# A change to a kernel

A Trainium2 kernel in Tile for eight cores. Each change is traced through the code before it is run; then its result is given, and at the end why.

## The reference

~~~python
import numpy as np
import jax
import jax.numpy as jnp
def _softmax(x, axis=-1):
    return jax.nn.softmax(x, axis=axis)
def _gelu(x):
    return jax.nn.gelu(x, approximate=True)
def _silu(x):
    return jax.nn.silu(x)
def _sigmoid(x):
    return jax.nn.sigmoid(x)
def _layernorm(x, axis=-1, eps=1e-05):
    m = jnp.mean(x, axis=axis, keepdims=True)
    v = jnp.var(x, axis=axis, keepdims=True)
    return (x - m) / jnp.sqrt(v + eps)
def _scatter_add(tgt, idx, src, axis=0):
    return tgt.at[idx].add(src)
def _segment_sum(src, seg, n):
    return jax.ops.segment_sum(src, seg, n)
kernel_name = 'mk_prb_d1_jaxref_r8_41c45a'
def setup_float32(seed: int=0):
    np.random.seed(seed)
    _w = jnp.asarray
    def _L0_attn_setup():
        import jax, jax.numpy as jnp
        import numpy as np
        D_MODEL = 128
        NUM_HEADS = 16
        HEAD_DIM = D_MODEL // NUM_HEADS
        BATCH = 64
        SEQ = 64
        def _rope(x):
            B, S, D = x.shape
            half = D // 2
            inv_freq = 1.0 / 10000.0 ** (jnp.arange(half, dtype=jnp.float32) / half)
            ang = jnp.arange(S, dtype=jnp.float32)[:, None] * inv_freq[None, :]
            cos, sin = (jnp.cos(ang), jnp.sin(ang))
            xe, xo = (x[..., 0::2], x[..., 1::2])
            out_e = xe * cos - xo * sin
            out_o = xe * sin + xo * cos
            return jnp.stack([out_e, out_o], axis=-1).reshape(B, S, D)
        key = jax.random.key(0)
        ks = jax.random.split(key, 9)
        s = 1.0 / np.sqrt(D_MODEL)
        return {'x': jax.random.normal(ks[0], (BATCH, SEQ, D_MODEL), dtype=jnp.float32), 'Wq': jax.random.normal(ks[1], (D_MODEL, D_MODEL), dtype=jnp.float32) * s, 'bq': jax.random.normal(ks[2], (D_MODEL,), dtype=jnp.float32) * s, 'Wk': jax.random.normal(ks[3], (D_MODEL, D_MODEL), dtype=jnp.float32) * s, 'bk': jax.random.normal(ks[4], (D_MODEL,), dtype=jnp.float32) * s, 'Wv': jax.random.normal(ks[5], (D_MODEL, D_MODEL), dtype=jnp.float32) * s, 'bv': jax.random.normal(ks[6], (D_MODEL,), dtype=jnp.float32) * s, 'Wo': jax.random.normal(ks[7], (D_MODEL, D_MODEL), dtype=jnp.float32) * s, 'bo': jax.random.normal(ks[8], (D_MODEL,), dtype=jnp.float32) * s}
    _L0_attn_in = _L0_attn_setup()
    def _L0_ffn_setup():
        import jax, jax.numpy as jnp
        import numpy as np
        FP8_MAX = 448.0
        def quant_fp8(x):
            amax = jnp.max(jnp.abs(x)).astype(jnp.float32)
            scale = jnp.minimum(FP8_MAX / jnp.maximum(amax, 1e-12), FP8_MAX)
            x_fp8 = jnp.clip(x * scale, -FP8_MAX, FP8_MAX).astype(jnp.float8_e4m3fn)
            return (x_fp8, 1.0 / scale)
        key = jax.random.key(0)
        k1, k2, k3 = jax.random.split(key, 3)
        B, S, IN, OUT = (4, 1024, 128, 128)
        input = jax.random.normal(k1, (B, S, IN), dtype=jnp.float32)
        bound = 1.0 / np.sqrt(IN)
        weight = jax.random.uniform(k2, (OUT, IN), dtype=jnp.float32, minval=-bound, maxval=bound)
        bias = jax.random.uniform(k3, (OUT,), dtype=jnp.float32, minval=-bound, maxval=bound)
        return {'input': input, 'weight': weight, 'bias': bias}
    _L0_ffn_in = _L0_ffn_setup()
    _d = {'L0_attn_x': _L0_attn_in['x'], 'L0_attn_Wq': _L0_attn_in['Wq'], 'L0_attn_bq': _L0_attn_in['bq'], 'L0_attn_Wk': _L0_attn_in['Wk'], 'L0_attn_bk': _L0_attn_in['bk'], 'L0_attn_Wv': _L0_attn_in['Wv'], 'L0_attn_bv': _L0_attn_in['bv'], 'L0_attn_Wo': _L0_attn_in['Wo'], 'L0_attn_bo': _L0_attn_in['bo'], 'L0_ffn_weight': _L0_ffn_in['weight'], 'L0_ffn_bias': _L0_ffn_in['bias']}
    _x0 = _d['L0_attn_x']
    _d['L0_attn_x'] = jax.random.normal(jax.random.fold_in(jax.random.key(0), 1), (32, 256, 128), dtype=_x0.dtype)
    del _x0
    return _d
def reference_float32(L0_attn_x, L0_attn_Wq, L0_attn_bq, L0_attn_Wk, L0_attn_bk, L0_attn_Wv, L0_attn_bv, L0_attn_Wo, L0_attn_bo, L0_ffn_weight, L0_ffn_bias):
    def _L0_attn_ref(x, Wq, bq, Wk, bk, Wv, bv, Wo, bo):
        import jax, jax.numpy as jnp
        import numpy as np
        D_MODEL = 128
        NUM_HEADS = 16
        HEAD_DIM = D_MODEL // NUM_HEADS
        BATCH = 64
        SEQ = 64
        def _rope(x):
            B, S, D = x.shape
            half = D // 2
            inv_freq = 1.0 / 10000.0 ** (jnp.arange(half, dtype=jnp.float32) / half)
            ang = jnp.arange(S, dtype=jnp.float32)[:, None] * inv_freq[None, :]
            cos, sin = (jnp.cos(ang), jnp.sin(ang))
            xe, xo = (x[..., 0::2], x[..., 1::2])
            out_e = xe * cos - xo * sin
            out_o = xe * sin + xo * cos
            return jnp.stack([out_e, out_o], axis=-1).reshape(B, S, D)
        B, S, D = x.shape
        q = _rope(x @ Wq.T + bq)
        k = _rope(x @ Wk.T + bk)
        v = x @ Wv.T + bv
        q = q.reshape(B, S, NUM_HEADS, HEAD_DIM).transpose(0, 2, 1, 3)
        k = k.reshape(B, S, NUM_HEADS, HEAD_DIM).transpose(0, 2, 1, 3)
        v = v.reshape(B, S, NUM_HEADS, HEAD_DIM).transpose(0, 2, 1, 3)
        scale = 1.0 / np.sqrt(HEAD_DIM)
        scores = jnp.einsum('bhqd,bhkd->bhqk', q, k) * scale
        attn = jax.nn.softmax(scores, axis=-1)
        vals = jnp.einsum('bhqk,bhkd->bhqd', attn, v)
        vals = vals.transpose(0, 2, 1, 3).reshape(B, S, D)
        return vals @ Wo.T + bo
    def _L0_ffn_ref(input, weight, bias):
        import jax, jax.numpy as jnp
        import numpy as np
        FP8_MAX = 448.0
        def quant_fp8(x):
            amax = jnp.max(jnp.abs(x)).astype(jnp.float32)
            scale = jnp.minimum(FP8_MAX / jnp.maximum(amax, 1e-12), FP8_MAX)
            x_fp8 = jnp.clip(x * scale, -FP8_MAX, FP8_MAX).astype(jnp.float8_e4m3fn)
            return (x_fp8, 1.0 / scale)
        prev_shape = input.shape
        x2d = input.reshape(-1, weight.shape[1])
        w_fp8, w_scale = quant_fp8(weight)
        x_fp8, x_scale = quant_fp8(x2d)
        acc = jnp.matmul(x_fp8.astype(jnp.float32), w_fp8.astype(jnp.float32).T)
        out2d = (acc * (x_scale * w_scale) + bias).astype(jnp.bfloat16)
        out = out2d.reshape(*prev_shape[:-1], weight.shape[0]).astype(input.dtype)
        return out
    x = L0_attn_x
    xn = _layernorm(x, axis=-1)
    x = x + _L0_attn_ref(xn, L0_attn_Wq, L0_attn_bq, L0_attn_Wk, L0_attn_bk, L0_attn_Wv, L0_attn_bv, L0_attn_Wo, L0_attn_bo) + _L0_ffn_ref(xn, L0_ffn_weight, L0_ffn_bias)
    return x
_drawn_inputs = setup_float32
def setup_float32(seed=0):
    import zlib
    import numpy as np
    out = dict(_drawn_inputs(seed))
    spreads = {}
    factors = {'L0_attn_bq': 6.245, 'L0_attn_bk': 8.0}
    for name, (base, spread) in spreads.items():
        noise = np.random.default_rng([zlib.crc32(name.encode()), seed]).standard_normal(out[name].shape)
        drawn = base * np.exp(spread * noise) if base else spread * noise
        out[name] = jnp.asarray(drawn.astype(out[name].dtype))
    for name, factor in factors.items():
        out[name] = (out[name] * factor).astype(out[name].dtype)
    return out
def setup_inputs():
    return {k: jnp.asarray(v).astype(jnp.bfloat16) for k, v in setup_float32(0).items()}
def reference(**inputs):
    out = reference_float32(**{k: v.astype(jnp.float32) for k, v in inputs.items()})
    return jax.tree.map(lambda v: v.astype(jnp.bfloat16), out)
~~~

## The kernel

This version passes the check below.

~~~python
import numpy as np
import concourse.bass as bass
import concourse.tile as tile
from concourse import mybir
from concourse.libnrt import (
    PhysicalAddress,
    get_dma_mask_from_physical,
    logical_to_physical_core_id,
)
DT = mybir.dt
AF = mybir.ActivationFunctionType
ALU = mybir.AluOpType
AX = mybir.AxisListType
ENG = mybir.EngineType
BF = DT.bfloat16
F32 = DT.float32
NB = 4
H = 16
VW = 10
SAFE = 1e18
EXP_SCALE = float(1.0 / np.sqrt(8.0))
VELT = float(2**20)
SUBN = float(1.5 * 2**14)
FMAX = 448.0
HOT = {2: 2, 4: 2, 5: 2, 6: 1, 9: 1, 10: 3, 11: 2, 12: 1, 13: 1, 14: 2, 15: 2, 16: 1, 17: 2, 18: 1, 19: 1, 20: 2, 21: 2}
def input_shard_spec():
    return {"L0_attn_x": (("core_a", "core_b", "hbm"), None, None)}
def _tables():
    import ml_dtypes
    d = np.arange(128)
    inv = 1.0 / 10000.0 ** ((d // 2).astype(np.float64) / 64.0)
    col = np.arange(256)
    pos = 2 * (col % 128) + col // 128
    ang = pos[None, :] * inv[:, None]
    sign = np.where(d % 2 == 0, -1.0, 1.0)[:, None]
    rope = np.stack([np.cos(ang), np.sin(ang) * sign], axis=1)
    ident = np.eye(128)
    perm = ident[:, d ^ 1]
    eye = np.concatenate([ident, perm], axis=1)
    mask = np.stack([((d % 32) // 8 == j) for j in range(4)], axis=1)
    bf = ml_dtypes.bfloat16
    return rope.astype(bf), eye.astype(bf), mask.astype(bf)
def kernel(tc, ins, outs):
    nc = tc.nc
    x = ins["L0_attn_x"]
    out = outs[0]
    rope_np, eye_np, mask_np = _tables()
    rope_d = nc.inline_tensor(np.concatenate([rope_np.reshape(128, 512), mask_np], axis=1), name="ropetab")
    eye_d = nc.inline_tensor(eye_np, name="eyetab")
    from contextlib import ExitStack
    with ExitStack() as es:
        cp = es.enter_context(tc.tile_pool(name="const", bufs=1))
        wk = es.enter_context(tc.tile_pool(name="work", bufs=2))
        pb = es.enter_context(tc.tile_pool(name="probs", bufs=6))
        ps_s = es.enter_context(tc.tile_pool(name="ps_s", bufs=2, space=bass.MemoryType.PSUM))
        ps_o = es.enter_context(tc.tile_pool(name="ps_o", bufs=1, space=bass.MemoryType.PSUM))
        ps_w = es.enter_context(tc.tile_pool(name="ps_w", bufs=1, space=bass.MemoryType.PSUM))
        every = cp.tile([1, 8], F32, name="every")
        flags = cp.tile([1, 8], F32, name="flags")
        recvx = cp.tile([128, 8, 1024], BF, name="recvx")
        recv = [cp.tile([128, 8, 256], BF, name=f"recv{b}") for b in range(NB)]
        with tc.collective(
            replica_groups=[list(range(8))],
            shared_outs=[every[:], flags[:], recvx[:]] + [r[:] for r in recv],
            sems=3 + NB,
        ) as cc:
            fallback = _body(tc, nc, ins, x, out, rope_d, eye_d, cp, wk, pb, ps_s, ps_o, ps_w, every, flags, recvx, recv, cc)
        fallback()
def _body(tc, nc, ins, x, out, rope_d, eye_d, cp, wk, pb, ps_s, ps_o, ps_w, every, flags, recvx, recv, cc):
    xt = cp.tile([128, NB, 2, 128], BF, name="xt")
    xv = x[:, :, :].rearrange("b (p i) d -> b p (i d)", i=2)
    eye = cp.tile([128, 256], BF, name="eye")
    ropem = cp.tile([128, 516], BF, name="ropem")
    wq = cp.tile([128, 128], BF, name="wq")
    wkk = cp.tile([128, 128], BF, name="wkk")
    wv = cp.tile([128, 128], BF, name="wv")
    wo = cp.tile([128, 128], BF, name="wo")
    wf = cp.tile([128, 128], BF, name="wf")
    bl = cp.tile([128, 4, 128], BF, name="bl")
    rb = cp.tile([128, 128], BF, name="rb")
    bvc = cp.tile([128, 1], BF, name="bvc")
    ones = cp.tile([128, 256], BF, name="ones")
    onef = cp.tile([1, 128], F32, name="onef")
    eps = cp.tile([128, 1], F32, name="eps")
    wT = cp.tile([128, 4, 128], BF, name="wT")
    wT2 = cp.tile([128, 2, 128], BF, name="wT2")
    st6 = cp.tile([128, NB * 2, 6], F32, name="st6")
    mv = cp.tile([128, NB * 2, 2], F32, name="mv")
    lnv = cp.tile([128, NB * 2], F32, name="lnv")
    rstd = cp.tile([128, NB * 2], F32, name="rstd")
    xn = cp.tile([128, NB * 2, 128], BF, name="xn")
    xT = cp.tile([128, NB, 256], BF, name="xT")
    qk = cp.tile([128, NB, 2, 256], BF, name="qk")
    qm = cp.tile([128, NB, 4, 256], BF, name="qm")
    vp = [cp.tile([128, 2, 544], BF, name=f"vp{b}") for b in range(NB)]
    onez = cp.tile([128, 160], BF, name="onez")
    amx = cp.tile([128, 2], F32, name="amx")
    ams = cp.tile([1, 2], F32, name="ams")
    scl = cp.tile([128, 8], F32, name="scl")
    wfq = cp.tile([128, 128], BF, name="wfq")
    wfT = cp.tile([128, 128], BF, name="wfT")
    wfb = cp.tile([128, 128], BF, name="wfb")
    fsc = cp.tile([128, 1], F32, name="fsc")
    xqT = cp.tile([128, NB, 256], BF, name="xqT")
    xb = cp.tile([128, NB, 2, 128], F32, name="xb")
    rz = cp.tile([128, NB, 256], F32, name="rz")
    lz = cp.tile([128, 256], F32, name="lz")
    zero = cp.tile([128, 1], F32, name="zero")
    outt = [cp.tile([128, 2, 128], BF, name=f"outt{b}") for b in range(NB)]
    warm = cp.tile([128, 256], BF, name="warm")
    row = cp.tile([1, 2], F32, name="row")
    bvb = cp.tile([128, 128], BF, name="bvb")
    bb = cp.tile([128, 1, 128], F32, name="bb")
    chk = cp.tile([128, NB], F32, name="chk")
    chkf = cp.tile([1, 1], F32, name="chkf")
    fl = cp.tile([1, 8], F32, name="fl")
    fls = cp.tile([1, 1], F32, name="fls")
    ok = cp.tile([1, 1], DT.int32, name="ok")
    onec = cp.tile([128, 1], F32, name="onec")
    def swap_bias():
        for m in range(2):
            sw = bl[0:1, 2:4, :].rearrange("p q (a two) -> p q a two", two=2)
            st = bl[0:1, 0:2, :].rearrange("p q (a two) -> p q a two", two=2)
            nc.gpsimd.tensor_copy(sw[:, :, :, m], st[:, :, :, 1 - m])
    nc.vector.memset(bl[:].rearrange("p a c -> p (a c)").bitcast(F32), 0.0)
    nc.sync.dma_start(out=xt[:, 0, :, :].rearrange("p i d -> p (i d)"), in_=xv[0])
    nc.sync.dma_start(out=eye[:], in_=eye_d[:, :])
    nc.sync.dma_start(out=wq[:], in_=ins["L0_attn_Wq"][:, :])
    nc.sync.dma_start(out=wkk[:], in_=ins["L0_attn_Wk"][:, :])
    nc.sync.dma_start(out=xt[:, 1, :, :].rearrange("p i d -> p (i d)"), in_=xv[1])
    nc.sync.dma_start(out=ropem[:], in_=rope_d[:, :])
    nc.sync.dma_start(out=wv[:], in_=ins["L0_attn_Wv"][:, :])
    nc.sync.dma_start(out=wo[:], in_=ins["L0_attn_Wo"][:, :])
    nc.sync.dma_start(out=xt[:, 2:NB, :, :].rearrange("p b i d -> p b (i d)"), in_=xv[2:NB].rearrange("b p c -> p b c"))
    nc.sync.dma_start(out=wf[:], in_=ins["L0_ffn_weight"][:, :])
    nc.vector.memset(warm[:], 1.0)
    nc.vector.memset(onec[:], 1.0)
    nc.vector.memset(eps[:], 1e-5)
    nc.vector.memset(onef[:], 1.0)
    nc.vector.memset(zero[:], 0.0)
    for b in range(2, NB):
        nc.gpsimd.memset(vp[b][:].rearrange("p k c -> p (k c)").bitcast(F32), 0.0)
    nc.gpsimd.dma_start(out=bl[0:1, 0, :], in_=ins["L0_attn_bq"][:].rearrange("(a d) -> a d", a=1))
    nc.gpsimd.dma_start(out=bl[0:1, 1, :], in_=ins["L0_attn_bk"][:].rearrange("(a d) -> a d", a=1))
    nc.gpsimd.memset(ones[:], 1.0)
    swap_bias()
    nc.gpsimd.memset(onez[:], 0.0)
    nc.gpsimd.memset(onez[:].rearrange("p (j c) -> p j c", c=40)[:, :, 0:8], 1.0)
    nc.gpsimd.memset(rb[:], 0.0)
    nc.gpsimd.dma_start(out=rb[0:1, :], in_=ins["L0_attn_bo"][:].rearrange("(a d) -> a d", a=1))
    nc.gpsimd.dma_start(out=rb[1:2, :], in_=ins["L0_ffn_bias"][:].rearrange("(a d) -> a d", a=1))
    nc.gpsimd.dma_start(out=bvc[:], in_=ins["L0_attn_bv"][:].rearrange("(p a) -> p a", a=1))
    ident = eye[:, 0:128]
    perm = eye[:, 128:256]
    cosb = ropem[:, 0:256].unsqueeze(1).broadcast_to([128, 2, 256])
    sinb = ropem[:, 256:512].unsqueeze(1).broadcast_to([128, 2, 256])
    mask = ropem[:, 512:516]
    nc.gpsimd.tensor_copy(bvb[:], bvc[:].broadcast_to([128, 128]))
    nc.gpsimd.memset(fl[:], 0.0)
    xt2 = xt[:].rearrange("p b i d -> p (b i d)")
    def arms():
        for arm in tc.SwitchCoreId([ENG.Pool, ENG.SP], n=256):
            rank = arm.logical % 8
            node = arm.node_id_4 & 1
            dst = logical_to_physical_core_id(arm.logical - rank, node, trn_type="TRN2")
            inc = 0
            for r in range(1, 8):
                src = logical_to_physical_core_id(arm.logical - rank + r, node, trn_type="TRN2")
                inc += bin(get_dma_mask_from_physical(src, dst)).count("1")
            def send(o, i, sem):
                pa = PhysicalAddress.from_phys(dst)
                cc.remote_dma(
                    o, i, remote_sem=cc.sems[sem], pid=pa.pnc, routing_id=pa.rid,
                    dma_engine_mask=get_dma_mask_from_physical(arm.pa.phys, dst),
                )
            yield rank, inc, send
    for rank, inc, send in arms():
        if rank == 0:
            nc.gpsimd.tensor_copy(recvx[:, 0, :], xt2)
        else:
            send(recvx[:, rank, :], xt2, 2 + NB)
    def pw_tile():
        return ps_w.tile([128, 512], F32, name="pw")
    def stats_dve(t0, t1):
        for t in range(t0, t1):
            nc.vector.bn_stats(st6[:, t, :], xt[:, t // 2, t % 2, :])
        for t in range(t0, t1):
            nc.vector.bn_aggr(mv[:, t, :], st6[:, t, :])
    def stats_act(t0, t1):
        nc.scalar.activation(lnv[:, t0:t1], mv[:, t0:t1, 1], AF.Ln, bias=eps[:])
        nc.scalar.activation(rstd[:, t0:t1], lnv[:, t0:t1], AF.Exp, scale=-0.5)
    def norm(dst, t):
        nc.vector.tensor_scalar(dst[:, t, :], xt[:, t // 2, t % 2, :], mv[:, t, 0:1], rstd[:, t : t + 1], ALU.subtract, ALU.mult)
    st = {}
    def tr_x(key, pw, bs):
        st[key] = pw
        for q, b in enumerate(bs):
            for i in range(2):
                nc.tensor.transpose(pw[:, 128 * q + 64 * i : 128 * q + 64 * i + 64].bitcast(BF), xn[:, 2 * b + i, :], ident)
    def ev_x(key, bs):
        nc.vector.tensor_copy(xT[:, bs[0] : bs[0] + len(bs), :].rearrange("p b c -> p (b c)"), st[key][:, 0 : 128 * len(bs)].bitcast(BF))
    def bias_mm(w, p=None, hot=0):
        st["p", w] = p = pw_tile() if p is None else p
        heat(p, hot)
        for z in range(2):
            nc.tensor.matmul(p[:, z * 256 : (z + 1) * 256], lhsT=bl[:, w + z, :], rhs=ones[:], start=z == 0, stop=False, skip_group_check=True)
    def proj_mm(b, w):
        p = st["p", w]
        for z in range(2):
            nc.tensor.matmul(p[:, z * 256 : (z + 1) * 256], lhsT=wT[:, w + z, :], rhs=xT[:, b, :], start=False, stop=True, skip_group_check=True)
    def rope_mul(w):
        st["t", w] = t = wk.tile([128, 2, 256], BF, name=f"t{w}")
        nc.vector.tensor_tensor(t[:], st["p", w][:].rearrange("p (z c) -> p z c", z=2), cosb if w == 0 else sinb, ALU.mult)
    def rope_add(b):
        nc.vector.tensor_tensor(qk[:, b], st["t", 0][:], st["t", 2][:], ALU.add)
    def qmask(b, j):
        nc.vector.tensor_scalar(qm[:, b, j, :], qk[:, b, 0, :], mask[:, j : j + 1], None, ALU.mult)
    def v_mm(b, pv=None):
        st["v"] = pv = pw_tile() if pv is None else pv
        for kt in range(2):
            nc.tensor.matmul(pv[:, kt * 128 : (kt + 1) * 128], lhsT=xT[:, b, kt * 128 : (kt + 1) * 128], rhs=wT2[:, 0, :], start=True, stop=True)
    def v_ev(b):
        dst = vp[b][:].rearrange("p k (j c) -> p k j c", c=136)[:, :, :, 0:128].rearrange("p k j (g w) -> p k j g w", w=32)[:, :, :, :, 0:8]
        nc.vector.tensor_copy(dst, st["v"][:, 0:256].rearrange("p (k g j d) -> p k j g d", k=2, g=4, j=4))
    def heat(pw, k=1, n=256):
        for _ in range(k):
            nc.tensor.matmul(pw[:, 512 - n : 512], lhsT=warm[:, 0:128], rhs=warm[:, 0:n], start=True, stop=True, skip_group_check=True)
    def split(k):
        b, r = divmod(k, 16)
        return b, r // 4, r % 4
    def s_mm(n):
        heads = list(range(3 * n, min(3 * n + 3, 64)))
        st["s", n] = s = ps_s.tile([128, 3, 512], F32, name="s")
        heat(s[:, 2], HOT.get(n, 0))
        for kt in range(2):
            for hh, k in enumerate(heads):
                b, j, g = split(k)
                r = 32 * g
                nc.tensor.matmul(s[:, hh, kt * 256 : kt * 256 + 256], lhsT=qk[r : r + 32, b, 1, kt * 128 : (kt + 1) * 128], rhs=qm[r : r + 32, b, j, :], start=True, stop=True)
    def s_exp(n):
        nh = min(3, 64 - 3 * n)
        p = pb.tile([128, 3, 512], BF, name="p")
        nc.scalar.activation(p[:, 0:nh, :], st.pop(("s", n))[:, 0:nh, :], AF.Exp, scale=EXP_SCALE)
        st["P", n] = p
    def pv(m, gs=range(4)):
        b, j, _ = split(4 * m)
        if j == 0 and b > 0 and gs[0] == 0:
            st["o", b] = ps_o.tile([128, 512], F32, name="o")
        o = st["o", b]
        for kt in range(2):
            for z in range(2):
                for g in gs:
                    n, hh = divmod(4 * m + g, 3)
                    w = onez[:, 32 * j : 32 * j + 32] if z else vp[b][:, kt, j * 128 + 32 * g : j * 128 + 32 * g + 32]
                    nc.tensor.matmul(
                        o[32 * g : 32 * g + 32, 256 * z : 256 * z + 256],
                        lhsT=w,
                        rhs=st["P", n][:, hh, kt * 256 : kt * 256 + 256],
                        start=j == 0 and kt == 0 and z == 0,
                        stop=j == 3 and kt == 1,
                        skip_group_check=True,
                        tile_position=(0, 32 * g),
                    )
    def amax_dve():
        nc.vector.tensor_reduce(amx[:, 0:1], xn[:].rearrange("p t d -> p (t d)"), AX.X, ALU.max, apply_absolute_value=True)
    def exchange():
        nc.gpsimd.tensor_reduce(ams[:], amx[:], AX.C, ALU.max)
        cc.remote_dma_broadcast_einops(every[:], ams[0:1, 0:1], remote_sem=cc.sems[0], repeat="R p f -> S p (R f)")
        cc.wait_inc(cc.sems[0], 16, acquire=[every[:]])
    def scale_row():
        nc.vector.tensor_reduce(row[:, 0:1], every[:], AX.X, ALU.max)
        nc.vector.tensor_copy(row[:, 1:2], ams[:, 1:2])
    def scale_mm():
        st["sc"] = st["v"][:, 256:258]
        nc.tensor.matmul(st["sc"][:, 0:2], lhsT=onef[:], rhs=row[:], start=True, stop=True)
    def scales():
        nc.vector.tensor_scalar(scl[:, 0:2], st["sc"][:, 0:2], 1e-12, None, ALU.max)
        nc.vector.reciprocal(scl[:, 2:4], scl[:, 0:2])
        nc.vector.tensor_scalar(scl[:, 0:2], scl[:, 2:4], FMAX, FMAX, ALU.mult, ALU.min)
        nc.vector.tensor_scalar(scl[:, 2:4], scl[:, 0:2], VELT, None, ALU.mult)
        nc.vector.reciprocal(scl[:, 4:6], scl[:, 0:2])
        nc.vector.tensor_tensor(fsc[:], scl[:, 4:5], scl[:, 5:6], ALU.mult)
    def tr_w():
        nc.tensor.transpose(st["bb"][:, 128:192].bitcast(BF), wf[:], ident)
    def ev_w():
        nc.vector.tensor_copy(wfb[:], st["bb"][:, 128:192].bitcast(BF))
    def quant(dst, src, n, k, tag, eng):
        d = wk.tile([128, n], F32, name=f"d{tag}")
        h = wk.tile([128, n], BF, name=f"h{tag}")
        r = wk.tile([128, n], BF, name=f"r{tag}")
        nc.vector.tensor_scalar(d[:], src, scl[:, k : k + 1], VELT - 1.0, ALU.mult, ALU.mult)
        nc.vector.scalar_tensor_tensor(h[:], src, scl[:, k + 2 : k + 3], d[:], ALU.mult, ALU.subtract)
        eng.tensor_scalar(r[:], h[:], SUBN, SUBN, ALU.add, ALU.subtract)
        eng.tensor_scalar(dst, r[:], -FMAX, FMAX, ALU.max, ALU.min)
    def quant_w():
        quant(wfq[:], wfb[:], 128, 1, "w", nc.vector)
        nc.vector.tensor_scalar(wfT[:], wfq[:], fsc[:], None, ALU.mult)
    def quant_x(b, eng):
        quant(xqT[:, b, :], xT[:, b, :], 256, 0, "x", eng)
    def bias_pe():
        st["bb"] = pw = pw_tile()
        nc.tensor.matmul(pw[:, 0:128], lhsT=bvb[:], rhs=wT2[:, 1, :], start=True, stop=False)
        nc.tensor.matmul(pw[:, 0:128], lhsT=ones[:, 0:128], rhs=rb[:], start=False, stop=True)
    def bias_ev():
        nc.vector.tensor_copy(bb[:, 0, :], st["bb"][:, 0:128])
        for b in range(NB):
            nc.gpsimd.tensor_tensor(xb[:, b], xt[:, b], bb[:].broadcast_to([128, 2, 128]), ALU.add)
    def fin_cp(b):
        st["oc", b] = oc = wk.tile([128, 512], F32, name="oc")
        nc.vector.tensor_copy(oc[:], st["o", b][:])
    def fin_ln(b, src=None):
        z = st["oc", b][:, 256:512] if src is None else src
        nc.scalar.activation(lz[:], z, AF.Ln)
    def fin_ex(b):
        nc.scalar.activation(rz[:, b, :], lz[:], AF.Exp, scale=-1.0)
    def fin_rc(b):
        nc.vector.reciprocal(rz[:, b, :], st["oc", b][:, 256:512])
    def fin_mul(b, src=None):
        st["vT", b] = vT = wk.tile([128, 256], BF, name="vT")
        o = st["oc", b][:, 0:256] if src is None else src
        nc.vector.tensor_tensor(vT[:], o, rz[:, b, :], ALU.mult)
    def fin_chk(b, src=None):
        z = st["oc", b][:, 256:512] if src is None else src
        t = wk.tile([128, 256], F32, name="ck")
        nc.vector.scalar_tensor_tensor(t[:], z, 1.0, rz[:, b, :], ALU.mult, ALU.add, accum_out=chk[:, b : b + 1])
    def chk_sum():
        c = pw_tile()
        nc.tensor.matmul(c[0:1, 0:NB], lhsT=onec[:], rhs=chk[:], start=True, stop=True)
        nc.vector.tensor_reduce(chkf[:], c[0:1, 0:NB], AX.X, ALU.add)
    def fin_f(b):
        st["f", b] = pw_tile()
        for i in range(2):
            nc.tensor.matmul(st["f", b][:, 128 * i : 128 * i + 128], lhsT=xqT[:, b, 128 * i : 128 * i + 128], rhs=wfT[:], start=i == 0, stop=False, skip_group_check=True)
    def fin_w(b):
        for i in range(2):
            nc.tensor.matmul(st["f", b][:, 128 * i : 128 * i + 128], lhsT=st["vT", b][:, 128 * i : 128 * i + 128], rhs=wT2[:, 1, :], start=False, stop=True, skip_group_check=True)
    def fin_o(b):
        nc.vector.tensor_tensor(outt[b][:].rearrange("p i d -> p (i d)"), st["f", b][:, 0:256], xb[:, b].rearrange("p i d -> p (i d)"), ALU.add)
    with tc.manual_schedule(engines={ENG.PE, ENG.DVE, ENG.Activation}):
        nc.scalar.preload_act_table_set("natural_log_exp_and_others")
        for b in range(2):
            nc.scalar.copy(vp[b][:].rearrange("p k c -> p (k c)").bitcast(F32), zero[:].broadcast_to([128, 544]))
        sa = ps_s.tile([128, 3, 512], F32, name="s")
        sb = ps_s.tile([128, 3, 512], F32, name="s")
        hp = ps_o.tile([128, 512], F32, name="o")
        heat(hp, 11)
        stats_dve(0, 2)
        stats_act(0, 2)
        tpv = sa[:, 0, 0:256].bitcast(BF).rearrange("p (a c) -> p a c", a=4)
        nc.tensor.transpose(tpv[:, 0, :], wq[:], ident)
        nc.tensor.transpose(tpv[:, 2, :], wq[:], perm)
        heat(hp, 1, 192)
        nc.tensor.transpose(tpv[:, 1, :], wkk[:], ident)
        nc.tensor.transpose(tpv[:, 3, :], wkk[:], perm)
        heat(hp, 3, 192)
        norm(xn, 0)
        norm(xn, 1)
        nc.scalar.copy(wT[:, 0:2, :], tpv[:, 0:2, :])
        nc.scalar.copy(wT[:, 2:4, :], tpv[:, 2:4, :])
        px = pw_tile()
        tr_x("x0", px, [0])
        bias_mm(0, sb[:, 0], 0)
        ev_x("x0", [0])
        proj_mm(0, 0)
        bias_mm(2, None, 0)
        proj_mm(0, 2)
        heat(hp, 12)
        stats_dve(2, 4)
        rope_mul(0)
        stats_act(2, 4)
        rope_mul(2)
        rope_add(0)
        qmask(0, 0)
        qmask(0, 1)
        s_mm(0)
        s_exp(0)
        s_mm(1)
        s_exp(1)
        norm(xn, 2)
        norm(xn, 3)
        tp2 = st["o", 0] = ps_o.tile([128, 512], F32, name="o")
        tp2v = tp2[:, 128:256].bitcast(BF).rearrange("p (a c) -> p a c", a=2)
        nc.tensor.transpose(tp2v[:, 0, :], wv[:], ident)
        nc.tensor.transpose(tp2v[:, 1, :], wo[:], ident)
        tr_x("x1", tp2, [1])
        bias_mm(0, None, 2)
        ev_x("x1", [1])
        nc.vector.tensor_copy(wT2[:], tp2v)
        qmask(0, 2)
        proj_mm(1, 0)
        v_mm(0, tp2[:, 256:512])
        rope_mul(0)
        v_ev(0)
        qmask(0, 3)
        bg = {n: [] for n in range(40)}
        L = lambda f, *a: (lambda: f(*a))
        def at(n, *fs):
            bg[n] += fs
        pre = {n: [] for n in range(40)}
        def pe(n, *fs):
            pre[n] += fs
        def prep(b, s):
            pe(s, L(bias_mm, 0), L(proj_mm, b, 0))
            at(s, L(rope_mul, 0))
            pe(s + 1, L(bias_mm, 2), L(proj_mm, b, 2))
            at(s + 1, L(rope_mul, 2), L(rope_add, b), L(qmask, b, 0))
            pe(s + 2, L(v_mm, b))
        pe(0, L(bias_mm, 2), L(proj_mm, 1, 2))
        at(0, L(rope_mul, 2), L(rope_add, 1), L(qmask, 1, 0), L(qmask, 1, 1))
        at(1, L(v_mm, 1), L(qmask, 1, 2), L(qmask, 1, 3), L(v_ev, 1))
        at(1, L(stats_dve, 4, 8))
        at(2, L(stats_act, 4, 8))
        at(3, L(norm, xn, 4), L(norm, xn, 5), L(norm, xn, 6), L(norm, xn, 7))
        at(4, lambda: tr_x("x2", pw_tile(), [2, 3]), L(ev_x, "x2", [2, 3]))
        at(6, L(fin_cp, 0))
        prep(2, 5)
        at(7, L(fin_ln, 0), L(qmask, 2, 1), L(v_ev, 2), L(qmask, 2, 2), L(qmask, 2, 3))
        pe(8, L(bias_pe), L(tr_w))
        at(8, L(fin_ex, 0), lambda: nc.vector.tensor_reduce(amx[:, 1:2], wf[:], AX.X, ALU.max, apply_absolute_value=True), L(amax_dve), L(exchange), L(ev_w), L(bias_ev))
        at(9, L(fin_mul, 0), L(fin_chk, 0))
        prep(3, 9)
        at(10, L(scale_row))
        pe(11, L(scale_mm))
        at(11, L(fin_cp, 1), L(qmask, 3, 1), L(scales), L(v_ev, 3), L(qmask, 3, 2))
        at(12, L(qmask, 3, 3), L(quant_w), L(quant_x, 0, nc.gpsimd), L(quant_x, 1, nc.gpsimd))
        at(13, L(fin_rc, 1))
        at(14, L(quant_x, 2, nc.gpsimd), L(fin_mul, 1), L(fin_chk, 1))
        pe(15, L(fin_f, 0), L(fin_w, 0))
        at(15, L(fin_o, 0))
        at(16, L(fin_cp, 2), L(quant_x, 3, nc.gpsimd))
        pe(17, L(fin_f, 1), L(fin_w, 1))
        at(17, L(fin_rc, 2), L(fin_o, 1))
        at(18, L(fin_mul, 2), L(fin_chk, 2))
        at(19, L(fin_f, 2), L(fin_w, 2), L(fin_o, 2))
        at(20, L(fin_f, 3))
        NU = 22
        for n in range(NU):
            if n + 2 < NU:
                s_mm(n + 2)
            for f in pre[n]:
                f()
            for m in range(16):
                if (4 * m + 3) // 3 == n and m < 15:
                    pv(m)
            if n == 20:
                pv(15, range(0, 3))
            if n == 21:
                pv(15, range(3, 4))
            if n + 2 < NU:
                s_exp(n + 2)
            for f in bg[n]:
                f()
        fin_ln(3, st["o", 3][:, 256:512])
        fin_ex(3)
        fin_mul(3, st["o", 3][:, 0:256])
        fin_w(3)
        fin_o(3)
        fin_chk(3, st["o", 3][:, 256:512])
        chk_sum()
    ov = out[:, :, :].rearrange("(r b) (p i) d -> b p r (i d)", b=NB, i=2)
    for rank, inc, send in arms():
        if rank == 0:
            for b in range(NB):
                nc.sync.dma_start(out=ov[b][:, 0, :], in_=outt[b][:].rearrange("p i d -> p (i d)"))
                cc.wait_inc(cc.sems[1 + b], inc, acquire=[recv[b][:]])
                nc.sync.dma_start(out=ov[b][:, 1:8, :], in_=recv[b][:, 1:8, :])
            cc.wait_inc(cc.sems[1 + NB], inc, acquire=[flags[:]])
            nc.gpsimd.tensor_copy(fl[:, 1:8], flags[:, 1:8])
            nc.gpsimd.tensor_copy(fl[:, 0:1], chkf[:])
            cc.wait_inc(cc.sems[2 + NB], inc, acquire=[recvx[:]])
        else:
            for b in range(NB):
                send(recv[b][:, rank, :], outt[b][:].rearrange("p i d -> p (i d)"), 1 + b)
            send(flags[0:1, rank : rank + 1], chkf[:], 1 + NB)
    nc.vector.tensor_reduce(fls[:], fl[:], AX.X, ALU.add)
    nc.vector.tensor_scalar(ok[:], fls[:], SAFE, None, ALU.is_le)
    def guarded(i):
        xf = wk.tile([128, 2, 128], BF, name="xf")
        xfv = xf[:].rearrange("p i d -> p (i d)")
        nc.sync.dma_start(out=xfv, in_=recvx[:].rearrange("p r c -> p (r c)")[:, bass.ds(i * 256, 256)])
        s6 = wk.tile([128, 2, 6], F32, name="g6")
        mvf = wk.tile([128, 2, 2], F32, name="gmv")
        rs = wk.tile([128, 2], F32, name="grs")
        xnf = wk.tile([128, 2, 128], BF, name="gxn")
        for t in range(2):
            nc.vector.bn_stats(s6[:, t, :], xf[:, t, :])
            nc.vector.bn_aggr(mvf[:, t, :], s6[:, t, :])
        nc.scalar.activation(rs[:], mvf[:, :, 1], AF.Ln, bias=eps[:])
        nc.scalar.activation(rs[:], rs[:], AF.Exp, scale=-0.5)
        for t in range(2):
            nc.vector.tensor_scalar(xnf[:, t, :], xf[:, t, :], mvf[:, t, 0:1], rs[:, t : t + 1], ALU.subtract, ALU.mult)
        pt = pw_tile()
        for t in range(2):
            nc.tensor.transpose(pt[:, 64 * t : 64 * t + 64].bitcast(BF), xnf[:, t, :], ident)
        nc.vector.tensor_copy(xT[:, 0, :], pt[:, 0:128].bitcast(BF))
        for w in (0, 2):
            bias_mm(w)
            proj_mm(0, w)
            rope_mul(w)
        rope_add(0)
        for j in range(4):
            qmask(0, j)
        v_mm(0)
        v_ev(0)
        quant_x(0, nc.vector)
        o = ps_o.tile([128, 512], F32, name="o")
        for k in range(16):
            j, g = divmod(k, 4)
            r = 32 * g
            s = ps_s.tile([128, 3, 512], F32, name="s")
            mx = wk.tile([128, 2], F32, name="gmx")
            zz = wk.tile([128, 2], F32, name="gz")
            p = wk.tile([128, 512], F32, name="gp")
            pn = wk.tile([128, 512], BF, name="gpn")
            pT = wk.tile([128, 512], BF, name="gpT")
            for t in range(2):
                nc.tensor.matmul(s[:, 0, t * 256 : t * 256 + 256], lhsT=qm[r : r + 32, 0, j, t * 128 : t * 128 + 128], rhs=qk[r : r + 32, 0, 1, :], start=True, stop=True)
            nc.vector.tensor_reduce(mx[:], s[:, 0, :].rearrange("p (t c) -> p t c", t=2), AX.X, ALU.max)
            nc.vector.tensor_scalar(mx[:], mx[:], -EXP_SCALE, None, ALU.mult)
            for t in range(2):
                nc.scalar.activation(p[:, t * 256 : t * 256 + 256], s[:, 0, t * 256 : t * 256 + 256], AF.Exp, bias=mx[:, t : t + 1], scale=EXP_SCALE, accum_out=zz[:, t : t + 1])
            nc.vector.reciprocal(zz[:], zz[:])
            for t in range(2):
                nc.vector.tensor_scalar(pn[:, t * 256 : t * 256 + 256], p[:, t * 256 : t * 256 + 256], zz[:, t : t + 1], None, ALU.mult)
            for kt in range(2):
                for t in range(2):
                    c = 64 * (2 * kt + t)
                    nc.tensor.transpose(s[:, 1, c : c + 64].bitcast(BF), pn[:, t * 256 + kt * 128 : t * 256 + kt * 128 + 128], ident)
            nc.vector.tensor_copy(pT[:], s[:, 1, 0:256].bitcast(BF))
            for kt in range(2):
                nc.tensor.matmul(o[r : r + 32, 0:256], lhsT=vp[0][:, kt, j * 128 + r : j * 128 + r + 32], rhs=pT[:, kt * 256 : kt * 256 + 256], start=j == 0 and kt == 0, stop=j == 3 and kt == 1, skip_group_check=True, tile_position=(0, r))
        st["vT", 0] = vT = wk.tile([128, 256], BF, name="vT")
        nc.vector.tensor_copy(vT[:], o[:, 0:256])
        fin_f(0)
        fin_w(0)
        of = wk.tile([128, 2, 128], BF, name="gof")
        t = wk.tile([128, 2, 128], F32, name="gt")
        nc.vector.tensor_tensor(t[:], xf[:], bb[:].broadcast_to([128, 2, 128]), ALU.add)
        nc.vector.tensor_tensor(of[:].rearrange("p i d -> p (i d)"), st["f", 0][:, 0:256], t[:].rearrange("p i d -> p (i d)"), ALU.add)
        nc.sync.dma_start(out=out[:, :, :].rearrange("b (p i) d -> b p (i d)", i=2)[bass.ds(i, 1)].rearrange("b p c -> p (b c)"), in_=of[:].rearrange("p i d -> p (i d)"))
    def fallback():
        v = nc.values_load(ok[0:1, 0:1], min_val=0, max_val=1)
        with tc.If(v == 0):
            with tc.For_i(0, 8 * NB, 1) as i:
                guarded(i)
    return fallback
~~~

## The check

Each version is built for the chip and then run in the instruction-level simulator with its race detector on. The run must end, and the outputs must be finite and agree with the reference within bounds. A version can fail by a data race, a semaphore race, a deadlock, NaN or inf, wrong values, a read of memory that it has not written, or a refusal by the build. The simulator fills memory that was never written with NaN and refuses most reads of bytes that still belong to an earlier tile. Tile gives a tile its slot at its first write; tiles of one tag take their slots in the order in which the code first writes them, while other ready work may be reordered; a deadlock over slots is found when the kernel is built. The race detector takes semaphore waits and drains, with what follows from them, as order. Queue order serves between TensorE's matmuls and transposes, except in the row-tile case below; on another engine it does not order a compute instruction's write after an earlier compute instruction's read, whatever the distance. It also counts as data races, when nothing orders them, two engines on one PSUM bank and 32-partition quadrant, reads included; two matmuls from different row tiles of one tiling mode into one bank and quadrant; and two Pool instructions in which different Q7 cores both read or both write the same 16 partitions, the cores being counted from each operand's start partition. A wait on an engine's compute instruction covers its earlier compute instructions. Most reads of SBUF or PSUM bytes last written under another tensor's name are refused, padding included.

## Change 1, to the kernel above

~~~diff
--- before.py
+++ after.py
@@ -55,7 +55,7 @@
         ps_s = es.enter_context(tc.tile_pool(name="ps_s", bufs=2, space=bass.MemoryType.PSUM))
         ps_o = es.enter_context(tc.tile_pool(name="ps_o", bufs=1, space=bass.MemoryType.PSUM))
         ps_w = es.enter_context(tc.tile_pool(name="ps_w", bufs=1, space=bass.MemoryType.PSUM))
-        every = cp.tile([1, 8], F32, name="every")
+        every = cp.tile([1, 16], F32, name="every")
         flags = cp.tile([1, 8], F32, name="flags")
         recvx = cp.tile([128, 8, 1024], BF, name="recvx")
         recv = [cp.tile([128, 8, 256], BF, name=f"recv{b}") for b in range(NB)]
@@ -83,7 +83,7 @@
     onef = cp.tile([1, 128], F32, name="onef")
     eps = cp.tile([128, 1], F32, name="eps")
     wT = cp.tile([128, 4, 128], BF, name="wT")
-    wT2 = cp.tile([128, 2, 128], BF, name="wT2")
+    wT2 = cp.tile([128, 3, 128], BF, name="wT2")
     st6 = cp.tile([128, NB * 2, 6], F32, name="st6")
     mv = cp.tile([128, NB * 2, 2], F32, name="mv")
     lnv = cp.tile([128, NB * 2], F32, name="lnv")
@@ -94,12 +94,13 @@
     qm = cp.tile([128, NB, 4, 256], BF, name="qm")
     vp = [cp.tile([128, 2, 544], BF, name=f"vp{b}") for b in range(NB)]
     onez = cp.tile([128, 160], BF, name="onez")
-    amx = cp.tile([128, 2], F32, name="amx")
-    ams = cp.tile([1, 2], F32, name="ams")
+    amx = cp.tile([128, 3], F32, name="amx")
+    ams = cp.tile([1, 3], F32, name="ams")
     scl = cp.tile([128, 8], F32, name="scl")
     wfq = cp.tile([128, 128], BF, name="wfq")
     wfT = cp.tile([128, 128], BF, name="wfT")
-    wfb = cp.tile([128, 128], BF, name="wfb")
+    wfb = wT2[:, 2, :]
+    ckacc = cp.tile([128, 256], F32, name="ckacc")
     fsc = cp.tile([128, 1], F32, name="fsc")
     xqT = cp.tile([128, NB, 256], BF, name="xqT")
     xb = cp.tile([128, NB, 2, 128], F32, name="xb")
@@ -111,7 +112,7 @@
     row = cp.tile([1, 2], F32, name="row")
     bvb = cp.tile([128, 128], BF, name="bvb")
     bb = cp.tile([128, 1, 128], F32, name="bb")
-    chk = cp.tile([128, NB], F32, name="chk")
+    chk = cp.tile([128, 2], F32, name="chk")
     chkf = cp.tile([1, 1], F32, name="chkf")
     fl = cp.tile([1, 8], F32, name="fl")
     fls = cp.tile([1, 1], F32, name="fls")
@@ -129,9 +130,9 @@
     nc.sync.dma_start(out=wkk[:], in_=ins["L0_attn_Wk"][:, :])
     nc.sync.dma_start(out=xt[:, 1, :, :].rearrange("p i d -> p (i d)"), in_=xv[1])
     nc.sync.dma_start(out=ropem[:], in_=rope_d[:, :])
+    nc.sync.dma_start(out=xt[:, 2:NB, :, :].rearrange("p b i d -> p b (i d)"), in_=xv[2:NB].rearrange("b p c -> p b c"))
     nc.sync.dma_start(out=wv[:], in_=ins["L0_attn_Wv"][:, :])
     nc.sync.dma_start(out=wo[:], in_=ins["L0_attn_Wo"][:, :])
-    nc.sync.dma_start(out=xt[:, 2:NB, :, :].rearrange("p b i d -> p b (i d)"), in_=xv[2:NB].rearrange("b p c -> p b c"))
     nc.sync.dma_start(out=wf[:], in_=ins["L0_ffn_weight"][:, :])
     nc.vector.memset(warm[:], 1.0)
     nc.vector.memset(onec[:], 1.0)
@@ -181,9 +182,12 @@
             send(recvx[:, rank, :], xt2, 2 + NB)
     def pw_tile():
         return ps_w.tile([128, 512], F32, name="pw")
-    def stats_dve(t0, t1):
+    def stats_bn(t0, t1):
         for t in range(t0, t1):
             nc.vector.bn_stats(st6[:, t, :], xt[:, t // 2, t % 2, :])
+    def stats_dve(t0, t1, bn=True):
+        if bn:
+            stats_bn(t0, t1)
         for t in range(t0, t1):
             nc.vector.bn_aggr(mv[:, t, :], st6[:, t, :])
     def stats_act(t0, t1):
@@ -213,8 +217,8 @@
         nc.vector.tensor_tensor(t[:], st["p", w][:].rearrange("p (z c) -> p z c", z=2), cosb if w == 0 else sinb, ALU.mult)
     def rope_add(b):
         nc.vector.tensor_tensor(qk[:, b], st["t", 0][:], st["t", 2][:], ALU.add)
-    def qmask(b, j):
-        nc.vector.tensor_scalar(qm[:, b, j, :], qk[:, b, 0, :], mask[:, j : j + 1], None, ALU.mult)
+    def qmask(b, j, eng=nc.vector):
+        eng.tensor_scalar(qm[:, b, j, :], qk[:, b, 0, :], mask[:, j : j + 1], None, ALU.mult)
     def v_mm(b, pv=None):
         st["v"] = pv = pw_tile() if pv is None else pv
         for kt in range(2):
@@ -261,15 +265,16 @@
                         skip_group_check=True,
                         tile_position=(0, 32 * g),
                     )
-    def amax_dve():
-        nc.vector.tensor_reduce(amx[:, 0:1], xn[:].rearrange("p t d -> p (t d)"), AX.X, ALU.max, apply_absolute_value=True)
+    def amax(c):
+        src = wf[:] if c == 2 else xn[:, 4 * c : 4 * c + 4, :].rearrange("p t d -> p (t d)")
+        nc.vector.tensor_reduce(amx[:, c : c + 1], src, AX.X, ALU.max, apply_absolute_value=True)
     def exchange():
         nc.gpsimd.tensor_reduce(ams[:], amx[:], AX.C, ALU.max)
-        cc.remote_dma_broadcast_einops(every[:], ams[0:1, 0:1], remote_sem=cc.sems[0], repeat="R p f -> S p (R f)")
+        cc.remote_dma_broadcast_einops(every[:], ams[0:1, 0:2], remote_sem=cc.sems[0], repeat="R p f -> S p (R f)")
         cc.wait_inc(cc.sems[0], 16, acquire=[every[:]])
     def scale_row():
         nc.vector.tensor_reduce(row[:, 0:1], every[:], AX.X, ALU.max)
-        nc.vector.tensor_copy(row[:, 1:2], ams[:, 1:2])
+        nc.vector.tensor_copy(row[:, 1:2], ams[:, 2:3])
     def scale_mm():
         st["sc"] = st["v"][:, 256:258]
         nc.tensor.matmul(st["sc"][:, 0:2], lhsT=onef[:], rhs=row[:], start=True, stop=True)
@@ -280,10 +285,6 @@
         nc.vector.tensor_scalar(scl[:, 2:4], scl[:, 0:2], VELT, None, ALU.mult)
         nc.vector.reciprocal(scl[:, 4:6], scl[:, 0:2])
         nc.vector.tensor_tensor(fsc[:], scl[:, 4:5], scl[:, 5:6], ALU.mult)
-    def tr_w():
-        nc.tensor.transpose(st["bb"][:, 128:192].bitcast(BF), wf[:], ident)
-    def ev_w():
-        nc.vector.tensor_copy(wfb[:], st["bb"][:, 128:192].bitcast(BF))
     def quant(dst, src, n, k, tag, eng):
         d = wk.tile([128, n], F32, name=f"d{tag}")
         h = wk.tile([128, n], BF, name=f"h{tag}")
@@ -298,7 +299,7 @@
     def quant_x(b, eng):
         quant(xqT[:, b, :], xT[:, b, :], 256, 0, "x", eng)
     def bias_pe():
-        st["bb"] = pw = pw_tile()
+        st["bb"] = pw = st["v"][:, 256:384]
         nc.tensor.matmul(pw[:, 0:128], lhsT=bvb[:], rhs=wT2[:, 1, :], start=True, stop=False)
         nc.tensor.matmul(pw[:, 0:128], lhsT=ones[:, 0:128], rhs=rb[:], start=False, stop=True)
     def bias_ev():
@@ -319,14 +320,22 @@
         st["vT", b] = vT = wk.tile([128, 256], BF, name="vT")
         o = st["oc", b][:, 0:256] if src is None else src
         nc.vector.tensor_tensor(vT[:], o, rz[:, b, :], ALU.mult)
-    def fin_chk(b, src=None):
-        z = st["oc", b][:, 256:512] if src is None else src
+    def fin_chk(b):
+        z = st["oc", b][:, 256:512]
+        if b == 0:
+            nc.gpsimd.tensor_tensor(ckacc[:], z, rz[:, b, :], ALU.add)
+        else:
+            t = wk.tile([128, 256], F32, name="ck")
+            nc.gpsimd.tensor_tensor(t[:], z, rz[:, b, :], ALU.add)
+            nc.gpsimd.tensor_tensor(ckacc[:], ckacc[:], t[:], ALU.add)
+    def chk_red():
+        nc.vector.tensor_reduce(chk[:, 0:1], ckacc[:], AX.X, ALU.add)
+    def chk_last(z):
         t = wk.tile([128, 256], F32, name="ck")
-        nc.vector.scalar_tensor_tensor(t[:], z, 1.0, rz[:, b, :], ALU.mult, ALU.add, accum_out=chk[:, b : b + 1])
-    def chk_sum():
+        nc.vector.scalar_tensor_tensor(t[:], z, 1.0, rz[:, 3, :], ALU.mult, ALU.add, accum_out=chk[:, 1:2])
         c = pw_tile()
-        nc.tensor.matmul(c[0:1, 0:NB], lhsT=onec[:], rhs=chk[:], start=True, stop=True)
-        nc.vector.tensor_reduce(chkf[:], c[0:1, 0:NB], AX.X, ALU.add)
+        nc.tensor.matmul(c[0:1, 0:2], lhsT=onec[:], rhs=chk[:], start=True, stop=True)
+        nc.vector.tensor_reduce(chkf[:], c[0:1, 0:2], AX.X, ALU.add)
     def fin_f(b):
         st["f", b] = pw_tile()
         for i in range(2):
@@ -368,6 +377,7 @@
         stats_dve(2, 4)
         rope_mul(0)
         stats_act(2, 4)
+        stats_bn(4, 6)
         rope_mul(2)
         rope_add(0)
         qmask(0, 0)
@@ -379,9 +389,10 @@
         norm(xn, 2)
         norm(xn, 3)
         tp2 = st["o", 0] = ps_o.tile([128, 512], F32, name="o")
-        tp2v = tp2[:, 128:256].bitcast(BF).rearrange("p (a c) -> p a c", a=2)
+        tp2v = tp2[:, 64:256].bitcast(BF).rearrange("p (a c) -> p a c", a=3)
         nc.tensor.transpose(tp2v[:, 0, :], wv[:], ident)
         nc.tensor.transpose(tp2v[:, 1, :], wo[:], ident)
+        nc.tensor.transpose(tp2v[:, 2, :], wf[:], ident)
         tr_x("x1", tp2, [1])
         bias_mm(0, None, 2)
         ev_x("x1", [1])
@@ -400,39 +411,29 @@
         def pe(n, *fs):
             pre[n] += fs
         def prep(b, s):
-            pe(s, L(bias_mm, 0), L(proj_mm, b, 0))
-            at(s, L(rope_mul, 0))
-            pe(s + 1, L(bias_mm, 2), L(proj_mm, b, 2))
-            at(s + 1, L(rope_mul, 2), L(rope_add, b), L(qmask, b, 0))
-            pe(s + 2, L(v_mm, b))
+            at(s, L(bias_mm, 0), L(proj_mm, b, 0), L(rope_mul, 0))
+            at(s + 1, L(bias_mm, 2), L(proj_mm, b, 2), L(rope_mul, 2), L(rope_add, b), L(qmask, b, 0))
+            at(s + 2, L(v_mm, b))
         pe(0, L(bias_mm, 2), L(proj_mm, 1, 2))
         at(0, L(rope_mul, 2), L(rope_add, 1), L(qmask, 1, 0), L(qmask, 1, 1))
-        at(1, L(v_mm, 1), L(qmask, 1, 2), L(qmask, 1, 3), L(v_ev, 1))
-        at(1, L(stats_dve, 4, 8))
-        at(2, L(stats_act, 4, 8))
-        at(3, L(norm, xn, 4), L(norm, xn, 5), L(norm, xn, 6), L(norm, xn, 7))
-        at(4, lambda: tr_x("x2", pw_tile(), [2, 3]), L(ev_x, "x2", [2, 3]))
-        at(6, L(fin_cp, 0))
-        prep(2, 5)
-        at(7, L(fin_ln, 0), L(qmask, 2, 1), L(v_ev, 2), L(qmask, 2, 2), L(qmask, 2, 3))
-        pe(8, L(bias_pe), L(tr_w))
-        at(8, L(fin_ex, 0), lambda: nc.vector.tensor_reduce(amx[:, 1:2], wf[:], AX.X, ALU.max, apply_absolute_value=True), L(amax_dve), L(exchange), L(ev_w), L(bias_ev))
-        at(9, L(fin_mul, 0), L(fin_chk, 0))
-        prep(3, 9)
-        at(10, L(scale_row))
-        pe(11, L(scale_mm))
-        at(11, L(fin_cp, 1), L(qmask, 3, 1), L(scales), L(v_ev, 3), L(qmask, 3, 2))
-        at(12, L(qmask, 3, 3), L(quant_w), L(quant_x, 0, nc.gpsimd), L(quant_x, 1, nc.gpsimd))
-        at(13, L(fin_rc, 1))
-        at(14, L(quant_x, 2, nc.gpsimd), L(fin_mul, 1), L(fin_chk, 1))
-        pe(15, L(fin_f, 0), L(fin_w, 0))
-        at(15, L(fin_o, 0))
-        at(16, L(fin_cp, 2), L(quant_x, 3, nc.gpsimd))
-        pe(17, L(fin_f, 1), L(fin_w, 1))
-        at(17, L(fin_rc, 2), L(fin_o, 1))
-        at(18, L(fin_mul, 2), L(fin_chk, 2))
-        at(19, L(fin_f, 2), L(fin_w, 2), L(fin_o, 2))
+        at(1, L(v_mm, 1), L(bias_pe), L(stats_dve, 6, 8), L(stats_dve, 4, 6, False), L(stats_act, 4, 8), L(v_ev, 1), L(bias_ev), L(qmask, 1, 2), L(qmask, 1, 3))
+        at(2, L(amax, 2), L(norm, xn, 4), L(norm, xn, 5), L(norm, xn, 6), L(norm, xn, 7))
+        at(3, lambda: tr_x("x2", pw_tile(), [2, 3]), L(ev_x, "x2", [2, 3]), L(amax, 0))
+        at(4, L(bias_mm, 0), L(proj_mm, 2, 0), L(rope_mul, 0), L(amax, 1), L(exchange))
+        at(5, L(bias_mm, 2), L(proj_mm, 2, 2), L(rope_mul, 2), L(fin_cp, 0), L(rope_add, 2), L(qmask, 2, 0))
+        at(6, L(v_mm, 2), L(qmask, 2, 1), L(v_ev, 2), L(qmask, 2, 2, nc.gpsimd), L(qmask, 2, 3, nc.gpsimd))
+        at(7, L(fin_ln, 0), L(bias_mm, 0), L(proj_mm, 3, 0), L(rope_mul, 0))
+        at(8, L(fin_ex, 0), L(bias_mm, 2), L(proj_mm, 3, 2), L(rope_mul, 2), L(scale_row), L(rope_add, 3), L(qmask, 3, 0))
+        at(9, L(v_mm, 3), L(scale_mm), L(scales), L(v_ev, 3), L(qmask, 3, 1, nc.gpsimd), L(fin_mul, 0), L(fin_chk, 0), L(quant_w), L(quant_x, 0, nc.gpsimd))
+        at(10, L(fin_cp, 1), L(quant_x, 1, nc.gpsimd), L(qmask, 3, 2, nc.gpsimd))
+        at(11, L(quant_x, 2, nc.gpsimd), L(qmask, 3, 3, nc.gpsimd))
+        at(12, L(fin_rc, 1), L(fin_mul, 1), L(fin_chk, 1), L(quant_x, 3, nc.gpsimd))
+        at(13, L(fin_f, 0), L(fin_w, 0), L(fin_o, 0))
+        at(15, L(fin_f, 1), L(fin_w, 1), L(fin_cp, 2), L(fin_o, 1))
+        at(16, L(fin_rc, 2), L(fin_mul, 2), L(fin_chk, 2))
+        at(18, L(fin_f, 2), L(fin_w, 2), L(fin_o, 2), L(chk_red))
         at(20, L(fin_f, 3))
+        late = {4: 7, 8: 12}
         NU = 22
         for n in range(NU):
             if n + 2 < NU:
@@ -440,7 +441,7 @@
             for f in pre[n]:
                 f()
             for m in range(16):
-                if (4 * m + 3) // 3 == n and m < 15:
+                if late.get(m, (4 * m + 3) // 3) == n and m < 15:
                     pv(m)
             if n == 20:
                 pv(15, range(0, 3))
@@ -455,8 +456,7 @@
         fin_mul(3, st["o", 3][:, 0:256])
         fin_w(3)
         fin_o(3)
-        fin_chk(3, st["o", 3][:, 256:512])
-        chk_sum()
+        chk_last(st["o", 3][:, 256:512])
     ov = out[:, :, :].rearrange("(r b) (p i) d -> b p r (i d)", b=NB, i=2)
     for rank, inc, send in arms():
         if rank == 0:
~~~

### Trace

1. The diff, in order.
- `every` grows to [1, 16]. `wT2` grows to three slabs. `amx` and `ams` go to three columns.
- `wfb` becomes the view `wT2[:, 2, :]`. `ckacc` [128, 256] F32 is new. `chk` shrinks to two columns.
- The load of `xt[:, 2:NB]` moves ahead of `wv` and `wo` on the SP queue.
- `stats_dve` is split, so `stats_bn(4, 6)` can run early. `qmask` takes an engine.
- `amax(c)` writes one of three columns. `exchange` sends two columns, and `scale_row` reads column 2.
- `tr_w` and `ev_w` go. `bias_pe` writes `st["v"][:, 256:384]` in place of a tile of its own.
- `fin_chk` moves to Pool with `ckacc`. `chk_red` and `chk_last` replace `chk_sum`.
- `tp2v` becomes `tp2[:, 64:256]` with `a=3`, and a transpose of `wf` is added.
- The background schedule is rewritten. `late = {4: 7, 8: 12}` delays two `pv` calls.

2. Exchange widths. Eight ranks each send `ams[0:1, 0:2]`, so `(R f)` is 8 × 2 = 16, which matches `every` [1, 16]. `amax(0)` covers xn tiles 0..3, `amax(1)` tiles 4..7, and `amax(2)` covers `wf`. All three columns of `amx` are written (n=2, 3, 4) before `exchange` at n=4. `row[:, 1:2]` takes `ams[:, 2:3]`, the weight maximum. The wait of 16 on `cc.sems[0]` is unchanged, and the number of broadcasts is unchanged too. Consistent.

3. Statistics. `stats_bn(4, 6)` fills `st6[:, 4:6, :]`. At n=1 `stats_dve(6, 8)` does tiles 6 and 7 in full, and `stats_dve(4, 6, False)` aggregates 4 and 5. Then `stats_act(4, 8)` reads `mv[:, 4:8, 1]`, with all four entries written. The moved load feeds `xt[:, 2:4]`, and Tile inserts the wait. Closed.

4. Probability slots under `late`. pv(4) takes heads 16..19, in P 5 and 6, and now runs at n=7. P 5's slot is reused by P 11 (six buffers), whose `s_exp(11)` comes at n=9, after pv(4). pv(8) takes heads 32..35, in P 10 and 11, at n=12; P 16 is written at n=14. No slot is wanted before its reader has been issued.

5. The single `ps_o` slot. pv(3) runs at n=5 (15 // 3) and `fin_cp(0)` follows in `bg[5]`; o for b=1 is first written at n=7. pv(7) runs at n=10 (31 // 3), then `fin_cp(1)` in `bg[10]`, and b=2 begins at n=12. pv(11) runs at n=15 (47 // 3), then `fin_cp(2)` in `bg[15]`, and b=3 begins at pv(12), n=17. Every evacuation precedes the next first write in the program order of PE and DVE, so no slot cycle arises here.

6. Masks against scores. Batch 2's first head is 32, in s_mm(10), issued at n=8; `qmask(2, 0)` is in `bg[5]`. Heads 40 on need s_mm(13), issued at n=11; the Pool masks are in `bg[6]`. Batch 3's first head is 48, in s_mm(16), issued at n=14; `qmask(3, 0)` is in `bg[8]` and the last Pool mask in `bg[11]`. Each producer comes earlier in the code. The Pool masks read `qk` and `mask` and write `qm`, all SBUF, so Pool's ban on PSUM is not touched.

7. Pool check. Does `fin_chk` read PSUM on Pool? `z = st["oc", b][:, 256:512]`, and `oc` is a `wk` tile in SBUF. `ckacc` is first written at b == 0 in full, then added to at b=1 and b=2. `chk_red` at n=18 fills `chk[:, 0:1]`, and `chk_last` fills column 1 by `accum_out`; both exist before the matmul over `chk[:]`. `chk_last` reads the PSUM `z` on DVE. Legal.

8. The pw bank. At n=1 `v_mm(1)` writes columns 0..255, and `bias_pe` writes 256..383 of the same bank with `start=True`. That start clears the bank's bits but not its data, and the v groups are already finished, so the v values survive. `v_ev(1)` reads 0..255 and `bias_ev` reads 256..383 before the next `pw_tile()` at n=3. At n=9 `scale_mm` writes columns 256..257 of `v_mm(3)`'s tile in the same way, and `scales` and `v_ev` read it before `fin_f(0)`. The Trainium skill's PSUM page says `first_mm` clears only bits, which closes the data question.

9. The `tp2` layout. `tp2v = tp2[:, 64:256].bitcast(BF)` is 192 F32 columns, 384 BF elements, so three slabs of 128 BF, or 64 F32 columns each:
- slab 0 (`wv`) at F32 columns 64..127;
- slab 1 (`wo`) at 128..191;
- slab 2 (`wf`) at 192..255.

Before the change the two slabs sat at 128..191 and 192..255.

10. Which other writers use `tp2`? `tr_x("x1", tp2, [1])` follows the three weight transposes. Its target is `pw[:, 128 * q + 64 * i : 128 * q + 64 * i + 64]` with q=0: for i=0 columns 0..63, for i=1 columns 64..127. Is the second one on top of slab 0? Yes: the whole of 64..127 is written again, now with the transpose of `xn[:, 3, :]`.

11. Does a reader take slab 0 before that write? The code reads:
- transposes of `wv`, `wo`, `wf`;
- `tr_x("x1", tp2, [1])`;
- `bias_mm(0, None, 2)`, in another tile;
- `ev_x("x1", [1])`, reading columns 0..127;
- `nc.vector.tensor_copy(wT2[:], tp2v)`.

The only reader of `wv`'s slab is the last line, after the overwrite. PE is under `manual_schedule`, and TensorE matmuls complete in program order, so the later transpose always wins. A 2-byte transpose overwrites and never accumulates. `xT` for batch 1 is right, but `wT2[:, 0, :]` receives xn tile 3 transposed in place of Wv transposed. Slabs 1 and 2 are intact.

12. Consequence. `v_mm` uses `rhs=wT2[:, 0, :]` for all four batches. Each v entry becomes a dot product of two normalised rows, 128 products of order one, so its typical size is about 11 where the true v is about 1, and it has no relation to Wv. The values stay finite. The softmax denominators use `onez`, not v, so `chk` is unaffected by this error and gives it no cause to trigger the fallback. The fallback would reuse the same `wT2` anyway. Every output row carries the wrong attention term through Wo.

13. Would a detector speak first? Both writes to 64..127 are TensorE instructions in queue order on one tile under one name, and Tile orders the DVE reads after them. That is no race, no unwritten byte and no foreign tile.

14. Remaining places. `wfb[:]` slices a view written by the `wT2` copy before `quant_w` at n=9. `wf` is loaded before its transpose by Tile's wait. Space grows by about 1 KiB for `ckacc`, which is small. A bf16 per-partition scalar on Pool's `tensor_scalar` is not something the Trainium skill covers; the printed lines give no refusal.

15. Weighing. The overlap in `tp2` is certain on every schedule and makes Wv disappear from the kernel. Nothing earlier was found that stops the build or the run. The forecast is a complete run with finite outputs that are far from the reference.

Verdict before the run: it gives wrong values (chance of passing: 3 in 100).

### Result

The version gave wrong values.

~~~text
AssertionError: relative error 1.597407e+00 > 2e-2
assert 1.5974074134472611 < 0.02
~~~

## Trying a fix

Steps 10 and 11 already found the fault behind relative error 1.597407e+00 against 2e-2: `tr_x("x1", tp2, [1])` overlaps slab 0 of `tp2v`. A repair must give all three slabs columns outside 0..127; `tp2[:, 128:320]` does so in the same bank.

~~~diff
--- before.py
+++ after.py
@@ -390,5 +390,5 @@
         norm(xn, 3)
         tp2 = st["o", 0] = ps_o.tile([128, 512], F32, name="o")
-        tp2v = tp2[:, 64:256].bitcast(BF).rearrange("p (a c) -> p a c", a=3)
+        tp2v = tp2[:, 128:320].bitcast(BF).rearrange("p (a c) -> p a c", a=3)
         nc.tensor.transpose(tp2v[:, 0, :], wv[:], ident)
         nc.tensor.transpose(tp2v[:, 1, :], wo[:], ident)
~~~

The slabs take 128..191, 192..255 and 256..319, clear of the x1 transposes in 0..127. The new overlap is with `v_mm(0, tp2[:, 256:512])`, but that matmul reads `wT2`, so it follows the copy that empties the `wf` slab, and `wfb` is already safe in `wT2`. The bank holds 512 columns, so space is unchanged. The remaining risk is a second wrong value hidden by the large error, or a detector report; the failing run reached the comparison, which makes the latter small. Chance of passing: 94 in 100.

The patched version passed the check.

The run confirms that the moved slabs give correct values in the simulator; the patched version was not run on a chip. The patch cures the fault, adds no wait beyond the one `v_mm(0)` already has on `wT2`, and gives up no part of the change. "A repair must give all three slabs columns outside 0..127" is too strong: emptying the slabs before `tr_x`, or giving `tr_x` other columns, would also serve.

## Why change 1 failed

The deciding rule is the code's column arithmetic: columns whose value is still to be read may not be written again between the write of that value and its read. Before the change, `tp2[:, 128:256]` with `a=2` left 0..127 to `tr_x`. The Trainium skill's TensorE and PSUM pages add that matmuls complete in program order and that a 2-byte transpose overwrites. A chip would be harmed the same way (not run).

The trace in hindsight. The forecast was right, and steps 9 to 11 decided it. Recounted, they hold, as do the slot, bank and head counts in steps 4 to 8. Step 14 left open whether Pool may take a bf16 per-partition scalar in `tensor_scalar`; the patched version keeps `qmask(2, 2, nc.gpsimd)` and passes, so the build and the simulator accept it, while a chip was not run. No step rested on left-out lines.

To carry over. When a change moves or widens a view of a shared PSUM tile, convert every slab to the tile's own columns and compare them with each other writer of the tile that is issued before the view is read.
